# A change to a kernel

A Trainium2 kernel in raw Bass. Each change is traced through the code before it is run; then its result is given, and at the end why.

## The inputs

From the reference program:

~~~python
kernel_name = 'mk_flamingo_gated_d1_seqx_r8_662c69'
~~~

The reference program's inputs, by name, type and shape:

~~~text
x: float32 [16, 128, 256]
ctx_2048: float32 [16, 128, 256]
g_xattn: float32 [1]
g_ffn: float32 [1]
L0_xattn_Wq: float32 [256, 256]
L0_xattn_bq: float32 [256]
L0_xattn_Wkv: float32 [256, 512]
L0_xattn_bkv: float32 [512]
L0_xattn_Wp: float32 [256, 256]
L0_xattn_bp: float32 [256]
L0_ffn_router_w: float32 [32, 256]
L0_ffn_expert_bias: float32 [32]
L0_ffn_gate_w: float32 [32, 128, 256]
L0_ffn_up_w: float32 [32, 128, 256]
L0_ffn_down_w: float32 [32, 256, 128]
L0_ffn_shared_gate_w: float32 [128, 256]
L0_ffn_shared_up_w: float32 [128, 256]
L0_ffn_shared_down_w: float32 [256, 128]
~~~

## The kernel

This version passes the check below. Parts that the changes do not touch are left out, as marked.

~~~python
from contextlib import ExitStack
import numpy as np
import concourse.bass as bass
from concourse import mybir
ALU = mybir.AluOpType
ACT = mybir.ActivationFunctionType
AX = mybir.AxisListType
F32 = mybir.dt.float32
BF16 = mybir.dt.bfloat16
F16 = mybir.dt.float16
U8 = mybir.dt.uint8
U16 = mybir.dt.uint16
I32 = mybir.dt.int32
U32 = mybir.dt.uint32
P = 128
ROUND = 1.5 * 2.0 ** 23
OFFSET = 1024.0
class Stage:
    def __init__(self, sem, step=1):
        self.sem, self.step, self.count = sem, step, 0
    def mark(self, instruction):
        instruction.then_inc(self.sem, self.step)
        self.count += self.step
        return self.sem, self.count
class Engine:
    def __init__(self, eng):
        self.eng, self.seen = eng, {}
    def need(self, *steps):
        for step in steps:
            if step is None:
                continue
            sem, value = step
            if self.seen.get(id(sem), 0) < value:
                self.seen[id(sem)] = value
                self.eng.wait_ge(sem, value)
        return self.eng
def build(nc, io):
    T, D = io["x"].shape
    H, HD = 16, D // 16
    E, K = io["router_wT"].shape[1], 4
    I = io["experts"].shape[1] // (E + 1) // (3 * D // P)
    NT, C = T // P, D // P
    PAIRS = H // 2
    REGION = T + P
    NTILE = (T * K - E) // P + E
    BIG = float(2 ** 17)
    SENT = -3.0e38
    FE = 2 * C * I + D
    LN255 = float(np.log(np.float64(255.0)))
    with ExitStack() as ctx:
        scopes = [ctx]
        def sb(name, shape, dt=F32):
            return scopes[-1].enter_context(nc.sbuf_tensor(name, shape, dt))
        def open_scope():
            scopes.append(ExitStack())
        def close_scope():
            scopes.pop().close()
        def stage(name, step=1):
            return Stage(ctx.enter_context(nc.semaphore(name)), step)
# ... lines 60 to 66 left out
        eb = sb("eb", [1, E])
        bias_e = sb("bias_e", [P, E])
        x2T = sb("x2T", [P, C, T])
        before = sb("before", [P, P], BF16)
        ones_sq = sb("ones_sq", [P, P], BF16)
        region0 = sb("region0", [P, E])
        key0 = sb("key0", [P, E])
        iota_i = sb("iota_i", [P, E], I32)
        lane_i = sb("lane_i", [P, 1], I32)
        lane = sb("lane", [P, 1])
        token_i = sb("token_i", [P, NT], I32)
        token = sb("token", [P, NT])
        load = sb("load", [P, E], BF16)
        pos_f = sb("pos_f", [P, NT, K])
        pos_i = sb("pos_i", [P, NT, K], I32)
        pick = sb("pick", [P, NT, K, E], BF16)
        share = sb("share", [P, NT, K])
        ones = sb("ones", [1, P])
        ident = sb("ident", [P, P])
        ident_b = sb("ident_b", [P, P], BF16)
        gates = sb("gates", [P, 2])
        banks = ctx.enter_context(nc.psum_tensor("banks", [P, 8, 512], F32))
        open_scope()
        qT = sb("qT", [P, H, T], BF16)
        kT = sb("kT", [P, PAIRS, T], BF16)
        v_int = sb("v_int", [P, NT, D], BF16)
        v_corr = sb("v_corr", [P, NT // 2, D], F16)
        minus_offset = sb("minus_offset", [P, P], F16)
        sq = sb("sq", [P, NT, H])
        neg_sq = sb("neg_sq", [P, NT, H])
        open_scope()
        wq = sb("wq", [P, C, D])
# ... lines 99 to 132 left out
        pool.need((consts.sem, consts.count))
        consts.mark(nc.gpsimd.tensor_scalar(key0[:], region0[:], -1.0, BIG, ALU.mult, ALU.add))
        consts.mark(nc.gpsimd.affine_select(out=before[:], in_=ones_sq[:], compare_op=ALU.is_gt, fill=0.0,
                                            base=0, pattern=[[1, P]], channel_multiplier=-1))
# ... lines 137 to 144 left out
        def then(instruction):
            dve.need(chain.mark(instruction))
        root_s = stage("root_s")
        def inverse_root(out, var, tmp, y, n):
            then(nc.vector.tensor_scalar(tmp, var, 1e-5, None, ALU.add))
            act.need((chain.sem, chain.count))
            got = root_s.mark(nc.scalar.activation(y, tmp, ACT.Sqrt))
            dve.need(got)
            then(nc.vector.reciprocal(out, y))
            then(nc.vector.tensor_tensor(out, out, tmp, ALU.mult))
            then(nc.vector.tensor_tensor(out, out, y, ALU.add))
            then(nc.vector.tensor_scalar(out, out, 0.5, None, ALU.mult))
            then(nc.vector.reciprocal(out, out))
        stats = sb("stats", [P, NT, 6])
        mv = sb("mv", [P, NT, 2])
# ... lines 160 to 179 left out
        def bank(k):
            return banks[:, k, :]
# ... lines 182 to 219 left out
        buf4_free = [None, None]
        def heads(row, w, w0, src, src_steps, scale, dst, keep_scale, split, count):
            for g in range(NT // 2):
                k = 2 + g % 2
# ... lines 224 to 260 left out
                for n in range(2):
                    k2 = 4 + n
                    pe.need(step, free.get(k2))
                    tb = bank(k2).bitcast(BF16)
                    for pair in range(PAIRS):
# ... lines 266 to 279 left out
        k_ready = heads(1, wkv, 0, cT, [got_c] * 8, 1.0, kT, None, True, 0)
        q_ready = heads(0, wq, 0, xT, xT_steps, 0.25, qT, sq, False, 1)
        then(nc.vector.tensor_scalar(neg_sq[:], sq[:], -1.0, None, ALU.mult))
        vproj = stage("vproj")
        vout = stage("vout")
        for c in range(C):
            for t in range(T // 512):
                k = t % 2
                pe.need(free.get(k))
                for d in range(C):
                    ins = nc.tensor.matmul(bank(k), wkv[:, d, D + c * P:D + (c + 1) * P],
                                           cT[:, d, t * 512:(t + 1) * 512], start=(d == 0), stop=(d == C - 1))
                act.need(vproj.mark(ins), (turned.sem, turned.count))
                free[k] = vout.mark(nc.scalar.activation(vT[:, c, t * 512:(t + 1) * 512], bank(k), ACT.Identity,
                                                         bias=bv[:, c:c + 1]))
        dve.need((vout.sem, vout.count))
        vmax = sb("vmax", [P, C])
        sv = sb("sv", [P, C])
        rv = sb("rv", [P, C])
        vTi = xT[:].bitcast(BF16)[:, :, 0:T]
        then(nc.vector.tensor_reduce(vmax[:], vT, AX.X, ALU.max, apply_absolute_value=True))
        then(nc.vector.tensor_scalar(sv[:], vmax[:], 1.0 / 127.0, 1e-8, ALU.mult, ALU.max))
        then(nc.vector.reciprocal(rv[:], sv[:]))
        for c in range(C):
            ins = nc.vector.tensor_scalar(vT[:, c, :], vT[:, c, :], rv[:, c:c + 1], 127.0, ALU.mult, ALU.min)
        then(ins)
        then(nc.vector.tensor_scalar(vT, vT, -127.0, ROUND, ALU.max, ALU.add))
        ins = nc.vector.tensor_scalar(vTi, vT, ROUND, None, ALU.subtract)
        v_round = ready4.mark(ins)
        dve.need(got_l)
# ... lines 310 to 313 left out
        for g in range(NT // 4):
            k = 2 + g % 2
            pe.need(v_round, free.get(k))
            tb = bank(k).bitcast(BF16)
            for n in range(4):
# ... lines 319 to 330 left out
        for g in range(NT // 4):
            k = 2 + g % 2
            pe.need(free.get(k))
            for n in range(4):
                ins = nc.tensor.matmul(bank(k)[0:2, (n // 2) * D:(n // 2 + 1) * D], ones_b[:], v_int[:, 4 * g + n, :],
# ... lines 336 to 338 left out
            then(nc.vector.tensor_copy(vs_hi, sums))
            then(nc.vector.tensor_tensor(vs_lo, sums, vs_hi, ALU.subtract))
            free[k] = (chain.sem, chain.count)
            then(nc.vector.tensor_scalar(vs_lo, vs_lo, ident[0:2, 1:2], None, ALU.mult))
            then(nc.vector.scalar_tensor_tensor(out=v_corr[0:2, 2 * g:2 * g + 2, :].rearrange("p n d -> p (n d)"),
                                                in0=vs_hi, scalar=ident[0:2, 0:1], in1=vs_lo,
                                                op0=ALU.mult, op1=ALU.add))
        v_ready2 = (chain.sem, chain.count)
        close_scope()
        NB = 4
        NW = 3
        words = sb("words", [P, NW, T], U16)
        pT = sb("pT", [P, NB, NT, P], F16)
        MR = 8
        hmax = sb("hmax", [P, MR, 4])
        htwo = sb("htwo", [P, MR, 2])
        nb_t = sb("nb_t", [P, MR, 1])
        nbias = sb("nbias", [P, MR, 1])
        psums = sb("psums", [P, NT, H, 2])
        norm = sb("norm", [P, NT, H])
        pool.need(q_ready, k_ready, v_ready, wp_scaled, v_ready2)
        filled = consts.mark(nc.gpsimd.memset(words[:], 0x6400))
        heads_out = xn
        s_mm, s_max, s_two, s_neg, s_bias, s_exp = (stage(n) for n in ("s_mm", "s_max", "s_two", "s_neg", "s_bias", "s_exp"))
        s_sc, s_pv = stage("s_sc"), stage("s_pv")
        s_turn = [stage(f"s_turn{n}", 16) for n in range(NB)]
        U = NT * H
        scored, maxd, scored2, expd, turnd, pvd, biasd, normd = ({} for _ in range(8))
        bytes_of = words[:].bitcast(U8).rearrange("p b (t two) -> p b t two", two=2)
        word_f16 = words[:].bitcast(F16)
        def score(out, u, k0):
            t, h = divmod(u, H)
            return nc.tensor.matmul(out, qT[:, h, t * P:(t + 1) * P], kT[:, h // 2, k0:k0 + 512], start=True, stop=True)
        def do_scores_max(u, m):
            j = 4 * u + m
            pe.need(k_ready, q_ready, maxd.get(j - 2), free.get(j % 2))
            scored[j] = s_mm.mark(score(bank(j % 2), u, m * 512))
        def do_max(u, m):
            j = 4 * u + m
            dve.need(scored[j], biasd.get(u - MR))
            maxd[j] = s_max.mark(nc.vector.tensor_reduce(hmax[:, u % MR, m:m + 1], bank(j % 2), AX.X, ALU.max))
        def do_bias(u):
            t, h = divmod(u, H)
            r = u % MR
            pool.need(maxd[4 * u + 3], expd.get(2 * (u - MR) + 1), q_ready)
            pool.need(s_two.mark(nc.gpsimd.tensor_scalar(htwo[:, r, :], hmax[:, r, 0:2], hmax[:, r, 2:3],
                                                         hmax[:, r, 3:4], ALU.max, ALU.max)))
            pool.need(s_neg.mark(nc.gpsimd.tensor_scalar(nb_t[:, r, :], htwo[:, r, 0:1], htwo[:, r, 1:2],
                                                         neg_sq[:, t, h:h + 1], ALU.max, ALU.mult)))
            biasd[u] = s_bias.mark(nc.gpsimd.tensor_scalar(nbias[:, r, :], nb_t[:, r, :], LN255, None, ALU.add))
        def do_scores_exp(u, half):
            j = 2 * u + half
            pe.need(expd.get(j - 2), free.get(3 + 2 * (j % 2)), free.get(4 + 2 * (j % 2)))
            for m in range(2):
                ins = score(bank(3 + 2 * (j % 2) + m), u, (2 * half + m) * 512)
            scored2[j] = s_sc.mark(ins)
        def do_exp(u, half):
            t, h = divmod(u, H)
            j = 2 * u + half
            b0 = 3 + 2 * (j % 2)
            act.need(scored2[j], biasd[u], filled, turnd.get(u - NW))
            expd[j] = s_exp.mark(nc.scalar.activation(
                bytes_of[:, u % NW, half * (T // 2):(half + 1) * (T // 2), 0:1],
                banks[:, b0:b0 + 2, :].rearrange("p m (n o) -> p (m n) o", o=1), ACT.Exp,
                bias=nbias[:, u % MR, :], scale=sq[:, t, h:h + 1], accum_out=psums[:, t, h, half:half + 1]))
        def do_turn(u):
            sp.need(expd[2 * u + 1], pvd.get(u - NB))
            turnd[u] = s_turn[u % NB].mark(nc.sync.dma_start_transpose(pT[:, u % NB, :, :], word_f16[:, u % NW, :]))
        def do_pv(u, half):
            t, h = divmod(u, H)
            cols = slice(h * HD, (h + 1) * HD)
            pe.need(turnd[u], v_ready, v_ready2, normd.get(t - 1))
            for kt in range(half * NT // 2, (half + 1) * NT // 2):
                ins = nc.tensor.matmul(bank(7)[:, cols], pT[:, u % NB, kt, :], v_int[:, kt, cols],
                                       start=(kt == 0), stop=(kt == NT - 1))
                if kt % 2 == 0:
                    nc.tensor.matmul(bank(7)[:, cols], minus_offset[:], v_corr[:, kt // 2, cols], start=False, stop=False)
            step = s_pv.mark(ins)
            if half == 1:
                pvd[u] = step
        by = {name: stage(f"by_{name}") for name in ("pe", "dve", "act", "pool")}
        queue = {"pe": pe, "dve": dve, "act": act, "pool": pool}
        def does(name, instruction):
            return by[name].mark(instruction)
        hT_t = sb("hT_t", [P, C, P])
        stat = sb("stat", [P, 6])
        mean_var = sb("mean_var", [P, 2])
        small = sb("small", [P, 8])
        logit = sb("logit", [P, E])
        w1, w2, w3, w4 = (sb(f"w{n}", [P, E]) for n in range(1, 5))
        score_e = sb("score_e", [P, E])
        choose = sb("choose", [P, E + 8])
        chosen = sb("chosen", [P, E + 8])
        top = sb("top", [P, 8])
        top4 = sb("top4", [P, 8])
        keys = sb("keys", [P, E])
        top_keys = sb("top_keys", [P, 8])
        mask = sb("mask", [P, E])
        mask_b = sb("mask_b", [P, E], BF16)
        prob = sb("prob", [P, E])
        picked = sb("picked", [P, K, E])
        consts.mark(nc.gpsimd.memset(choose[:], SENT))
        fillers = consts.mark(nc.gpsimd.memset(top4[:], SENT))
        st_x = stage("st_x", 16)
        st_xn = stage("st_xn", 16)
        post_bank = bank(2)
        half_a, half_b = post_bank[:, 0:D], post_bank[:, D:2 * D]
        def do_norm_scale(t):
            n = norm[:, t, :]
            pool.need(expd[2 * (t * H + H - 1) + 1])
            dve.need(does("pool", nc.gpsimd.tensor_tensor(n, psums[:, t, :, 0], psums[:, t, :, 1], ALU.add)))
            pool.need(does("dve", nc.vector.reciprocal(n, n)))
            normd[t] = does("pool", nc.gpsimd.tensor_scalar(n, n, 1e-8, None, ALU.max))
        def do_norm(t):
            dve.need(normd[t], pvd[t * H + H - 1])
            normd[t] = does("dve", nc.vector.tensor_tensor(
                heads_out[:, t, :].rearrange("p (h d) -> p h d", h=H), bank(7)[:, 0:D].rearrange("p (h d) -> p h d", h=H),
                norm[:, t, :].unsqueeze(2).broadcast_to([P, H, HD]), ALU.mult))
        def finished(t):
            def inverse_root_step(x, y, t1):
                pool.need(does("pool", nc.gpsimd.tensor_tensor(t1, y, y, ALU.mult)))
                pool.need(does("pool", nc.gpsimd.tensor_tensor(t1, t1, x, ALU.mult)))
                yield
                pool.need(does("pool", nc.gpsimd.tensor_scalar(t1, t1, -0.5, 1.5, ALU.mult, ALU.add)))
                pool.need(does("pool", nc.gpsimd.tensor_tensor(y, y, t1, ALU.mult)))
                yield
            def inverse_root_of(x, y, t1, x_step):
                dve.need(x_step)
                a = does("dve", nc.vector.tensor_scalar(y.bitcast(I32), x.bitcast(I32), 1, None, ALU.arith_shift_right))
                yield
                pool.need(a)
                pool.need(does("pool", nc.gpsimd.tensor_scalar(y.bitcast(I32), y.bitcast(I32), -1.0, float(0x5f3759df),
                                                               ALU.mult, ALU.add)))
                for _ in range(3):
                    yield from inverse_root_step(x, y, t1)
            pe.need(normd[t], free.get(2), by_now("dve"), by_now("pool"), by_now("act"))
            for c in range(C):
                ins = nc.tensor.transpose(half_a[:, c * P:(c + 1) * P], heads_out[:, t, c * P:(c + 1) * P], ident[:])
# ... lines 477 to 487 left out
            xt = x_sb[:, t, :]
            a = does("dve", nc.vector.scalar_tensor_tensor(out=xt, in0=half_a, scalar=gates[:, 0:1], in1=xt,
                                                           op0=ALU.mult, op1=ALU.add))
            yield
# ... lines 492 to 496 left out
            yield
            v, r, t1 = small[:, 0:1], small[:, 1:2], small[:, 2:3]
            pool.need(a)
            a = does("pool", nc.gpsimd.tensor_scalar(v, mean_var[:, 1:2], 1e-5, None, ALU.add))
            yield
            yield from inverse_root_of(v, r, t1, a)
            dve.need(by_now("pool"))
            a = does("dve", nc.vector.tensor_scalar(xn[:, t, :], xt, mean_var[:, 0:1], r, ALU.subtract, ALU.mult))
            yield
            sp.need(a)
# ... lines 507 to 512 left out
            act.need(a)
            ts = slice(t * P, (t + 1) * P)
            a = x2T_ready[t] = does("act", nc.scalar.copy(x2T[:, :, ts], half_a.rearrange("p (c t) -> p c t", c=C)))
            yield
            pe.need(a)
# ... lines 518 to 524 left out
            dve.need(a)
            a = does("dve", nc.vector.scalar_tensor_tensor(out=w1[:], in0=logit[:], scalar=-1.0, in1=logit[:],
                                                           op0=ALU.mult, op1=ALU.min))
            yield
            act.need(a)
            a = does("act", nc.scalar.activation(w2[:], w1[:], ACT.Exp))
            yield
            pool.need(a)
            a = does("pool", nc.gpsimd.tensor_scalar(w3[:], w2[:], 2.0, None, ALU.add))
            yield
            dve.need(a)
            a = does("dve", nc.vector.reciprocal(w3[:], w3[:]))
            yield
            pool.need(a)
            pool.need(does("pool", nc.gpsimd.tensor_tensor(w3[:], w3[:], w2[:], ALU.mult)))
            pool.need(does("pool", nc.gpsimd.tensor_tensor(w4[:], w3[:], w3[:], ALU.mult)))
            yield
            pool.need(does("pool", nc.gpsimd.tensor_scalar(w1[:], w4[:], 1 / 15, 1 / 13, ALU.mult, ALU.add)))
            for m in (11, 9, 7, 5, 3, 1):
                pool.need(does("pool", nc.gpsimd.tensor_tensor(w1[:], w1[:], w4[:], ALU.mult)))
                pool.need(does("pool", nc.gpsimd.tensor_scalar(w1[:], w1[:], 1 / m, None, ALU.add)))
                yield
            pool.need(does("pool", nc.gpsimd.tensor_tensor(w1[:], w1[:], w3[:], ALU.mult)))
            pool.need(does("pool", nc.gpsimd.tensor_scalar(w1[:], w1[:], 2.0, None, ALU.mult)))
            yield
            pool.need(does("pool", nc.gpsimd.tensor_scalar(w2[:], logit[:], 0.0, None, ALU.max)))
            a = does("pool", nc.gpsimd.tensor_tensor(w1[:], w1[:], w2[:], ALU.add))
            yield
            yield from inverse_root_of(w1[:], w2[:], w4[:], a)
            pool.need(does("pool", nc.gpsimd.tensor_tensor(score_e[:], w2[:], w1[:], ALU.mult)))
            pool.need(fillers, gate_step)
            a = does("pool", nc.gpsimd.tensor_tensor(choose[:, 0:E], score_e[:], bias_e[:], ALU.add))
            yield
            dve.need(a)
            a = does("dve", nc.vector.max(top[:], choose[:]))
            yield
            pool.need(a)
            a = does("pool", nc.gpsimd.tensor_copy(top4[:, 0:K], top[:, 0:K]))
            yield
            dve.need(a)
            a = does("dve", nc.vector.match_replace(chosen[:], top4[:], choose[:], SENT))
            yield
            pool.need(a)
            pool.need(does("pool", nc.gpsimd.tensor_scalar(mask[:], chosen[:, 0:E], SENT, None, ALU.is_equal)))
            marked = does("pool", nc.gpsimd.tensor_copy(mask_b[:], mask[:]))
            a = does("pool", nc.gpsimd.tensor_tensor(prob[:], mask[:], score_e[:], ALU.mult))
            yield
            pe.need(marked)
            nc.tensor.matmul(half_b[:, 0:E], before[:], mask_b[:], start=True, stop=False)
            ranked = does("pe", nc.tensor.matmul(half_b[:, 0:E], ones_sq[:], load[:], start=False, stop=True))
            dve.need(a)
            b = does("dve", nc.vector.tensor_reduce(small[:, 4:5], prob[:], AX.X, ALU.add))
            yield
            dve.need(ranked)
            a = does("dve", nc.vector.scalar_tensor_tensor(out=keys[:], in0=half_b[:, 0:E], scalar=-1.0, in1=key0[:],
                                                           op0=ALU.mult, op1=ALU.add))
            pool.need(b)
            b = does("pool", nc.gpsimd.tensor_scalar(small[:, 4:5], small[:, 4:5], 1e-20, None, ALU.add))
            yield
            dve.need(b)
            b = does("dve", nc.vector.reciprocal(small[:, 5:6], small[:, 4:5]))
            pool.need(a, ranked)
            a = does("pool", nc.gpsimd.tensor_tensor(keys[:], keys[:], mask[:], ALU.mult))
            does("pool", nc.gpsimd.tensor_tensor(load[:], load[:], mask_b[:], ALU.add))
            yield
            dve.need(a)
            top_key = does("dve", nc.vector.max(top_keys[:], keys[:]))
            pool.need(b)
            pool.need(does("pool", nc.gpsimd.tensor_scalar(small[:, 5:6], small[:, 5:6], 0.5, gates[:, 1:2],
                                                           ALU.mult, ALU.mult)))
            does("pool", nc.gpsimd.tensor_scalar(prob[:], prob[:], small[:, 5:6], None, ALU.mult))
            yield
            pool.need(top_key)
            pool.need(does("pool", nc.gpsimd.tensor_scalar(pos_f[:, t, :], top_keys[:, 0:K], -1.0, BIG, ALU.mult, ALU.add)))
            a = does("pool", nc.gpsimd.tensor_copy(pos_i[:, t, :], pos_f[:, t, :]))
            yield
            pool.need(a, slots_clear)
            for k in range(K):
                st_x.mark(nc.gpsimd.indirect_dma_start(
                    out=io["slots"], out_offset=bass.IndirectOffsetOnAxis(ap=pos_i[:, t, k:k + 1].bitcast(U32), axis=0),
                    in_=token[:, t:t + 1], in_offset=None))
                yield
            for k in range(K):
                pool.need(does("pool", nc.gpsimd.tensor_scalar(pick[:, t, k, :], keys[:], top_keys[:, k:k + 1], None,
                                                               ALU.is_equal)))
                a = does("pool", nc.gpsimd.tensor_tensor(picked[:, k, :], pick[:, t, k, :], prob[:], ALU.mult))
                yield
            dve.need(a)
            share_ready[t] = does("dve", nc.vector.tensor_reduce(share[:, t, :], picked[:], AX.X, ALU.add))
        def by_now(name):
            return by[name].sem, by[name].count
        x2T_ready, share_ready = {}, {}
        tiles_open = []
        def advance():
            for g in list(tiles_open[:1]):
                if next(g, "over") == "over":
                    tiles_open.remove(g)
        LAG_X, LAG_V = 2, 5
        for i in range(U + LAG_V):
            a, v = i - LAG_X, i - LAG_V
            for half in range(2):
                if i < U:
                    do_scores_max(i, 2 * half)
                    do_max(i, 2 * half)
                if 0 <= a < U:
                    do_scores_exp(a, half)
                    do_exp(a, half)
                advance()
                if i < U:
                    do_scores_max(i, 2 * half + 1)
                    do_max(i, 2 * half + 1)
                if v >= 0:
                    do_pv(v, half)
                if v >= 0 and v % H == H - 1:
                    do_norm_scale(v // H) if half == 0 else do_norm(v // H)
                if half == 0:
                    advance()
            if i < U:
                do_bias(i)
            if 0 <= a < U:
                do_turn(a)
            if v >= 0 and v % H == H - 1:
                tiles_open.append(finished(v // H))
            advance()
        while tiles_open:
            advance()
        close_scope()
        open_scope()
        over = (by_now("pe"), by_now("dve"), by_now("act"), by_now("pool"), expd[2 * U - 1])
        for k in range(8):
            free[k] = None
        W = sb("W", [P, E + 1, FE])
# ... lines 657 to 687 left out
        then(nc.vector.tensor_scalar(tmp[:], count[:], float(P - 1), 1.0 / P, ALU.add, ALU.mult))
        then(nc.vector.tensor_scalar(tmp[:], tmp[:], 0.5 - 0.5 / P, ROUND, ALU.subtract, ALU.add))
        then(nc.vector.tensor_scalar(ntile[:], tmp[:], ROUND, None, ALU.subtract))
        then(nc.vector.tensor_copy(ends[0][:], ntile[:]))
        step, q = 1, 0
# ... lines 693 to 699 left out
        then(nc.vector.tensor_scalar(le[:], end[:], tile_no[:], None, ALU.is_le))
        then(nc.vector.tensor_reduce(e_t[:], le[:], AX.X, ALU.add))
        then(nc.vector.tensor_tensor(tmp[:], le[:], end[:], ALU.mult))
        then(nc.vector.tensor_reduce(s1[:, 1:2], tmp[:], AX.X, ALU.max))
        then(nc.vector.tensor_scalar(first[:], tile_no[:], s1[:, 1:2], None, ALU.subtract))
        then(nc.vector.tensor_scalar(s1[:, 0:1], e_t[:], float(REGION // P), None, ALU.mult))
        then(nc.vector.tensor_scalar(first_i[:], first[:], s1[:, 0:1], None, ALU.add))
# ... lines 707 to 712 left out
            in_offset=bass.IndirectOffsetOnAxis(ap=first_i[:, 0:1].bitcast(U32), axis=0)))
        pe.need((chain.sem, chain.count))
        a = does("pe", nc.tensor.matmul(bank(1)[:, 0:P], ones_f[:], spread[:], start=True, stop=True))
        dve.need(a)
        then(nc.vector.tensor_copy(expert_i[:], bank(1)[0:1, 0:P]))
        expert_ready = (chain.sem, chain.count)
        pe.need(got_list)
        a = does("pe", nc.tensor.transpose(bank(0)[:, 0:P], lists[:], ident[:]))
        dve.need(a)
        then(nc.vector.tensor_copy(rows_i[:], bank(0)[:, 0:P]))
        rows_ready = (chain.sem, chain.count)
        shift = sb("shift", [P, E])
        moved = sb("moved", [P, NT * K, E])
        y_f = sb("y_f", [P, NT * K])
        y_i = sb("y_i", [P, NT * K], I32)
        then(nc.vector.tensor_tensor(shift[:], end[:], ntile[:], ALU.subtract))
        then(nc.vector.tensor_scalar(shift[:], shift[:], float(P), None, ALU.mult))
        then(nc.vector.tensor_tensor(shift[:], shift[:], region0[:], ALU.subtract))
        then(nc.vector.tensor_tensor(moved[:], pick[:].rearrange("p n k e -> p (n k) e"),
                                     shift[:].unsqueeze(1).broadcast_to([P, NT * K, E]), ALU.mult))
        then(nc.vector.tensor_reduce(y_f[:], moved[:], AX.X, ALU.add))
        then(nc.vector.tensor_tensor(y_f[:], y_f[:], pos_f[:].rearrange("p n k -> p (n k)"), ALU.add))
        then(nc.vector.tensor_copy(y_i[:], y_f[:]))
        y_ready = (chain.sem, chain.count)
        J = NT + NTILE
        NX = 3
        xg = sb("xg", [P, NX, D])
        xgT = sb("xgT", [P, 2, C, P])
        gu = sb("gu", [P, 2, 2 * I])
        th = sb("th", [P, 2, I])
        hid = sb("hid", [P, 2, I])
        hidT = sb("hidT", [I, 2, P])
        NY = 3
        y_sb = sb("y_sb", [P, NY, D])
        half_gate = sb("half_gate", [P, 1])
        then(nc.vector.tensor_scalar(half_gate[:], gates[:, 1:2], 0.5, None, ALU.mult))
        ld_xg = [stage(f"ld_xg{n}", 16) for n in range(NX)]
        st_y = [stage(f"st_y{n}", 16) for n in range(NY)]
# ... lines 751 to 755 left out
        def mark(name, j, ins):
            done[name][j] = st[name].mark(ins)
        def fetch(j):
            if j >= NT:
                g = j - NT
                pool.need(done["t_turn"].get(j - NX))
                fetched[j] = ld_xg[g % NX].mark(nc.gpsimd.indirect_dma_start(
                    out=xg[:, g % NX, :], out_offset=None, in_=io["x_norm"],
                    in_offset=bass.IndirectOffsetOnAxis(ap=rows_i[:, g:g + 1].bitcast(U32), axis=0)))
        def turn_rows(j):
            if j >= NT:
                pe.need(fetched[j], done["t_copy"].get(j - 2))
                for c in range(C):
                    ins = nc.tensor.transpose(bank(j % 2)[:, c * P:(c + 1) * P], xg[:, (j - NT) % NX, c * P:(c + 1) * P], ident[:])
                mark("t_turn", j, ins)
                act.need(done["t_turn"][j], done["t_gu"].get(j - 2))
                mark("t_copy", j, nc.scalar.copy(xgT[:, j % 2].rearrange("p c t -> p (c t)"), bank(j % 2)[:, 0:D]))
        def weights(j):
            if j < NT:
                pe.need(got_shared)
                return E
            pe.need(got_exp, expert_ready)
            return nc.tensor.value_load(expert_i[0:1, j - NT:j - NT + 1], min_val=0, max_val=E - 1)
        def gate_up(j, e):
            pe.need(done["t_clip"].get(j - 2), done["t_copy"].get(j) if j >= NT else x2T_ready[j])
            src = x2T[:, :, j * P:(j + 1) * P] if j < NT else xgT[:, j % 2]
            for c in range(C):
                w = W[:, bass.ds(e, 1), c * 2 * I:(c + 1) * 2 * I].rearrange("p o f -> p (o f)")
                ins = nc.tensor.matmul(bank(2 + j % 2)[:, 0:2 * I], src[:, c, :], w, start=(c == 0), stop=(c == C - 1))
            mark("t_gu", j, ins)
        def hidden(j):
            q = j % 2
            dve.need(done["t_gu"][j], done["t_hid"].get(j - 2), done["t_tanh"].get(j - 2))
            mark("t_clip", j, nc.vector.tensor_scalar(gu[:, q, :], bank(2 + q)[:, 0:2 * I], 7.0, -7.0, ALU.min, ALU.max))
            act.need(done["t_clip"][j], done["t_gate"].get(j - 2))
            mark("t_tanh", j, nc.scalar.activation(th[:, q, :], gu[:, q, 0:I], ACT.Tanh, scale=0.5))
        def hidden2(j):
            q = j % 2
            dve.need(done["t_tanh"][j], done["t_hturn"].get(j - 2), done["t_clip"][j])
            mark("t_gate", j, nc.vector.scalar_tensor_tensor(out=hid[:, q, :], in0=th[:, q, :], scalar=1.0,
                                                             in1=gu[:, q, 0:I], op0=ALU.add, op1=ALU.mult))
            dve.need(done["t_gate"][j])
            mark("t_hid", j, nc.vector.tensor_tensor(hid[:, q, :], hid[:, q, :], gu[:, q, I:2 * I], ALU.mult))
        def turn_hidden(j):
            q = j % 2
            pe.need(done["t_hid"][j], done["t_hcopy"].get(j - 2))
            mark("t_hturn", j, nc.tensor.transpose(bank(4 + q)[:, 0:P], hid[:, q, :], ident[:]))
        def copy_hidden(j):
            q = j % 2
            dve.need(done["t_hturn"][j], done["t_down"].get(j - 2))
            mark("t_hcopy", j, nc.vector.tensor_copy(hidT[:, q, :], bank(4 + q)[:, 0:P]))
        def down(j, e):
            q = j % 2
            pe.need(done["t_hcopy"][j], done["t_out"].get(j - 2))
            w = W[:, bass.ds(e, 1), 2 * C * I:FE].rearrange("p o f -> p (o f)")
            mark("t_down", j, nc.tensor.matmul(bank(6 + q)[:, 0:D], hidT[:, q, :], w, start=True, stop=True))
        def finish(j):
# ... lines 813 to 819 left out
            g = j - NT
            act.need(done["t_down"][j], stored.get(j - NY))
            mark("t_out", j, nc.scalar.copy(y_sb[:, g % NY, :], bank(6 + q)[:, 0:D]))
            sp.need(done["t_out"][j])
# ... lines 824 to 827 left out
        for i in range(J + 4):
            if i < J:
                turn_rows(i)
                if i + NX < J and i >= NT:
                    fetch(i + NX)
            if 0 <= i - 4:
# ... lines 834 to 839 left out
                experts_of[i - 1] = weights(i - 1)
                gate_up(i - 1, experts_of[i - 1])
                hidden(i - 1)
            if 0 <= i - 2 < J:
                hidden2(i - 2)
        NG = 8
        yg = sb("yg", [P, NG, D])
        ld_yg = [stage(f"ld_yg{n}", 16) for n in range(NG)]
        s_acc = stage("s_acc")
        st_o = stage("st_o", 16)
        acc = []
        pool.need(y_ready, *(stored[j] for j in range(J - NY, J)))
        dve.need(share_ready[NT - 1])
        for m in range(NT * K):
            t, k = divmod(m, K)
            pool.need(acc[m - NG] if m >= NG else None)
            got = ld_yg[m % NG].mark(nc.gpsimd.indirect_dma_start(
                out=yg[:, m % NG, :], out_offset=None, in_=io["y_rows"],
                in_offset=bass.IndirectOffsetOnAxis(ap=y_i[:, m:m + 1].bitcast(U32), axis=0)))
            dve.need(got, acc[-1] if acc else None)
            acc.append(s_acc.mark(nc.vector.scalar_tensor_tensor(out=x_sb[:, t, :], in0=yg[:, m % NG, :],
                                                                 scalar=share[:, t, k:k + 1], in1=x_sb[:, t, :],
                                                                 op0=ALU.mult, op1=ALU.add)))
            if k == K - 1:
                sp.need(acc[-1])
# ... lines 865 to 867 left out
def kernel(x, ctx_2048, g_xattn, g_ffn, L0_xattn_Wq, L0_xattn_bq, L0_xattn_Wkv, L0_xattn_bkv, L0_xattn_Wp,
# ... lines 869 to 873 left out
    D = x.shape[-1]
# ... lines 875 to 895 left out
    io = {k: nc.dram_tensor(f"in_{k}", a.shape, mybir.dt.from_np(a.dtype), kind="ExternalInput").ap()
          for k, a in arrays.items()}
    T = arrays["x"].shape[0]
    io["out"] = nc.dram_tensor("out_y", (T, D), F32, kind="ExternalOutput").ap()
    E, K = arrays["router_wT"].shape[1], 4
    io["slots"] = nc.dram_tensor("slots", (E * (T + 128), 1), F32, kind="Internal").ap()
    io["x_norm"] = nc.dram_tensor("x_norm", (T, D), F32, kind="Internal").ap()
    io["y_rows"] = nc.dram_tensor("y_rows", (((T * K - E) // 128 + E) * 128, D), F32, kind="Internal").ap()
# ... lines 904 to 907 left out
~~~

## The check

Each version is built for the chip and then run in the instruction-level simulator with its race detector on. The run must end, and the outputs must be finite and agree with the reference within bounds. A version can fail by a data race, a semaphore race, a deadlock, NaN or inf, wrong values, a read of memory that it has not written, or a refusal by the build. The simulator fills memory that was never written with NaN and refuses most reads of bytes that still belong to an earlier tile.

## Change 1, to the kernel above

~~~diff
--- before.py
+++ after.py
@@ -77,9 +77,10 @@
         token_i = sb("token_i", [P, NT], I32)
         token = sb("token", [P, NT])
         load = sb("load", [P, E], BF16)
-        pos_f = sb("pos_f", [P, NT, K])
         pos_i = sb("pos_i", [P, NT, K], I32)
-        pick = sb("pick", [P, NT, K, E], BF16)
+        score_e = sb("score_e", [P, NT, E])
+        keys = sb("keys", [P, NT, E])
+        top_keys = sb("top_keys", [P, NT, 8])
         share = sb("share", [P, NT, K])
         ones = sb("ones", [1, P])
         ident = sb("ident", [P, P])
@@ -352,8 +353,8 @@
         MR = 8
         hmax = sb("hmax", [P, MR, 4])
         htwo = sb("htwo", [P, MR, 2])
-        nb_t = sb("nb_t", [P, MR, 1])
-        nbias = sb("nbias", [P, MR, 1])
+        nb_t = sb("nb_t", [P, MR])
+        nbias = sb("nbias", [P, MR])
         psums = sb("psums", [P, NT, H, 2])
         norm = sb("norm", [P, NT, H])
         pool.need(q_ready, k_ready, v_ready, wp_scaled, v_ready2)
@@ -380,12 +381,12 @@
         def do_bias(u):
             t, h = divmod(u, H)
             r = u % MR
-            pool.need(maxd[4 * u + 3], expd.get(2 * (u - MR) + 1), q_ready)
-            pool.need(s_two.mark(nc.gpsimd.tensor_scalar(htwo[:, r, :], hmax[:, r, 0:2], hmax[:, r, 2:3],
-                                                         hmax[:, r, 3:4], ALU.max, ALU.max)))
-            pool.need(s_neg.mark(nc.gpsimd.tensor_scalar(nb_t[:, r, :], htwo[:, r, 0:1], htwo[:, r, 1:2],
-                                                         neg_sq[:, t, h:h + 1], ALU.max, ALU.mult)))
-            biasd[u] = s_bias.mark(nc.gpsimd.tensor_scalar(nbias[:, r, :], nb_t[:, r, :], LN255, None, ALU.add))
+            two = slice(r, r + 2)
+            pool.need(maxd[4 * u + 7], expd.get(2 * (u + 1 - MR) + 1), q_ready)
+            pool.need(s_two.mark(nc.gpsimd.tensor_tensor(htwo[:, two, :], hmax[:, two, 0:2], hmax[:, two, 2:4], ALU.max)))
+            pool.need(s_neg.mark(nc.gpsimd.tensor_tensor(nb_t[:, two], htwo[:, two, 0], htwo[:, two, 1], ALU.max)))
+            pool.need(s_neg.mark(nc.gpsimd.tensor_tensor(nb_t[:, two], nb_t[:, two], neg_sq[:, t, h:h + 2], ALU.mult)))
+            biasd[u] = biasd[u + 1] = s_bias.mark(nc.gpsimd.tensor_scalar(nbias[:, two], nb_t[:, two], LN255, None, ALU.add))
         def do_scores_exp(u, half):
             j = 2 * u + half
             pe.need(expd.get(j - 2), free.get(3 + 2 * (j % 2)), free.get(4 + 2 * (j % 2)))
@@ -400,7 +401,7 @@
             expd[j] = s_exp.mark(nc.scalar.activation(
                 bytes_of[:, u % NW, half * (T // 2):(half + 1) * (T // 2), 0:1],
                 banks[:, b0:b0 + 2, :].rearrange("p m (n o) -> p (m n) o", o=1), ACT.Exp,
-                bias=nbias[:, u % MR, :], scale=sq[:, t, h:h + 1], accum_out=psums[:, t, h, half:half + 1]))
+                bias=nbias[:, u % MR:u % MR + 1], scale=sq[:, t, h:h + 1], accum_out=psums[:, t, h, half:half + 1]))
         def do_turn(u):
             sp.need(expd[2 * u + 1], pvd.get(u - NB))
             turnd[u] = s_turn[u % NB].mark(nc.sync.dma_start_transpose(pT[:, u % NB, :, :], word_f16[:, u % NW, :]))
@@ -426,17 +427,11 @@
         small = sb("small", [P, 8])
         logit = sb("logit", [P, E])
         w1, w2, w3, w4 = (sb(f"w{n}", [P, E]) for n in range(1, 5))
-        score_e = sb("score_e", [P, E])
         choose = sb("choose", [P, E + 8])
         chosen = sb("chosen", [P, E + 8])
         top = sb("top", [P, 8])
         top4 = sb("top4", [P, 8])
-        keys = sb("keys", [P, E])
-        top_keys = sb("top_keys", [P, 8])
-        mask = sb("mask", [P, E])
         mask_b = sb("mask_b", [P, E], BF16)
-        prob = sb("prob", [P, E])
-        picked = sb("picked", [P, K, E])
         consts.mark(nc.gpsimd.memset(choose[:], SENT))
         fillers = consts.mark(nc.gpsimd.memset(top4[:], SENT))
         st_x = stage("st_x", 16)
@@ -551,9 +546,9 @@
             a = does("pool", nc.gpsimd.tensor_tensor(w1[:], w1[:], w2[:], ALU.add))
             yield
             yield from inverse_root_of(w1[:], w2[:], w4[:], a)
-            pool.need(does("pool", nc.gpsimd.tensor_tensor(score_e[:], w2[:], w1[:], ALU.mult)))
+            pool.need(does("pool", nc.gpsimd.tensor_tensor(score_e[:, t, :], w2[:], w1[:], ALU.mult)))
             pool.need(fillers, gate_step)
-            a = does("pool", nc.gpsimd.tensor_tensor(choose[:, 0:E], score_e[:], bias_e[:], ALU.add))
+            a = does("pool", nc.gpsimd.tensor_tensor(choose[:, 0:E], score_e[:, t, :], bias_e[:], ALU.add))
             yield
             dve.need(a)
             a = does("dve", nc.vector.max(top[:], choose[:]))
@@ -565,38 +560,25 @@
             a = does("dve", nc.vector.match_replace(chosen[:], top4[:], choose[:], SENT))
             yield
             pool.need(a)
-            pool.need(does("pool", nc.gpsimd.tensor_scalar(mask[:], chosen[:, 0:E], SENT, None, ALU.is_equal)))
-            marked = does("pool", nc.gpsimd.tensor_copy(mask_b[:], mask[:]))
-            a = does("pool", nc.gpsimd.tensor_tensor(prob[:], mask[:], score_e[:], ALU.mult))
-            yield
-            pe.need(marked)
+            a = does("pool", nc.gpsimd.tensor_scalar(mask_b[:], chosen[:, 0:E], SENT, None, ALU.is_equal))
+            yield
+            pe.need(a)
             nc.tensor.matmul(half_b[:, 0:E], before[:], mask_b[:], start=True, stop=False)
             ranked = does("pe", nc.tensor.matmul(half_b[:, 0:E], ones_sq[:], load[:], start=False, stop=True))
+            yield
+            dve.need(ranked)
+            a = does("dve", nc.vector.scalar_tensor_tensor(out=keys[:, t, :], in0=half_b[:, 0:E], scalar=-1.0,
+                                                           in1=key0[:], op0=ALU.mult, op1=ALU.add))
+            yield
+            pool.need(a, ranked)
+            a = does("pool", nc.gpsimd.tensor_tensor(keys[:, t, :], keys[:, t, :], mask_b[:], ALU.mult))
+            does("pool", nc.gpsimd.tensor_tensor(load[:], load[:], mask_b[:], ALU.add))
+            yield
             dve.need(a)
-            b = does("dve", nc.vector.tensor_reduce(small[:, 4:5], prob[:], AX.X, ALU.add))
-            yield
-            dve.need(ranked)
-            a = does("dve", nc.vector.scalar_tensor_tensor(out=keys[:], in0=half_b[:, 0:E], scalar=-1.0, in1=key0[:],
-                                                           op0=ALU.mult, op1=ALU.add))
-            pool.need(b)
-            b = does("pool", nc.gpsimd.tensor_scalar(small[:, 4:5], small[:, 4:5], 1e-20, None, ALU.add))
-            yield
-            dve.need(b)
-            b = does("dve", nc.vector.reciprocal(small[:, 5:6], small[:, 4:5]))
-            pool.need(a, ranked)
-            a = does("pool", nc.gpsimd.tensor_tensor(keys[:], keys[:], mask[:], ALU.mult))
-            does("pool", nc.gpsimd.tensor_tensor(load[:], load[:], mask_b[:], ALU.add))
-            yield
-            dve.need(a)
-            top_key = does("dve", nc.vector.max(top_keys[:], keys[:]))
-            pool.need(b)
-            pool.need(does("pool", nc.gpsimd.tensor_scalar(small[:, 5:6], small[:, 5:6], 0.5, gates[:, 1:2],
-                                                           ALU.mult, ALU.mult)))
-            does("pool", nc.gpsimd.tensor_scalar(prob[:], prob[:], small[:, 5:6], None, ALU.mult))
-            yield
-            pool.need(top_key)
-            pool.need(does("pool", nc.gpsimd.tensor_scalar(pos_f[:, t, :], top_keys[:, 0:K], -1.0, BIG, ALU.mult, ALU.add)))
-            a = does("pool", nc.gpsimd.tensor_copy(pos_i[:, t, :], pos_f[:, t, :]))
+            a = does("dve", nc.vector.max(top_keys[:, t, :], keys[:, t, :]))
+            yield
+            pool.need(a)
+            a = does("pool", nc.gpsimd.tensor_scalar(pos_i[:, t, :], top_keys[:, t, 0:K], -1.0, BIG, ALU.mult, ALU.add))
             yield
             pool.need(a, slots_clear)
             for k in range(K):
@@ -604,22 +586,16 @@
                     out=io["slots"], out_offset=bass.IndirectOffsetOnAxis(ap=pos_i[:, t, k:k + 1].bitcast(U32), axis=0),
                     in_=token[:, t:t + 1], in_offset=None))
                 yield
-            for k in range(K):
-                pool.need(does("pool", nc.gpsimd.tensor_scalar(pick[:, t, k, :], keys[:], top_keys[:, k:k + 1], None,
-                                                               ALU.is_equal)))
-                a = does("pool", nc.gpsimd.tensor_tensor(picked[:, k, :], pick[:, t, k, :], prob[:], ALU.mult))
                 yield
-            dve.need(a)
-            share_ready[t] = does("dve", nc.vector.tensor_reduce(share[:, t, :], picked[:], AX.X, ALU.add))
         def by_now(name):
             return by[name].sem, by[name].count
-        x2T_ready, share_ready = {}, {}
+        x2T_ready = {}
         tiles_open = []
         def advance():
             for g in list(tiles_open[:1]):
                 if next(g, "over") == "over":
                     tiles_open.remove(g)
-        LAG_X, LAG_V = 2, 5
+        LAG_X, LAG_V = 3, 6
         for i in range(U + LAG_V):
             a, v = i - LAG_X, i - LAG_V
             for half in range(2):
@@ -639,8 +615,8 @@
                     do_norm_scale(v // H) if half == 0 else do_norm(v // H)
                 if half == 0:
                     advance()
-            if i < U:
-                do_bias(i)
+            if i < U and i % 2 == 1:
+                do_bias(i - 1)
             if 0 <= a < U:
                 do_turn(a)
             if v >= 0 and v % H == H - 1:
@@ -722,18 +698,36 @@
         then(nc.vector.tensor_copy(rows_i[:], bank(0)[:, 0:P]))
         rows_ready = (chain.sem, chain.count)
         shift = sb("shift", [P, E])
-        moved = sb("moved", [P, NT * K, E])
-        y_f = sb("y_f", [P, NT * K])
+        pick = sb("pick", [P, NT, K, E])
+        moved = sb("moved", [P, NT, K, E])
+        weight = sb("weight", [P, NT, E])
+        total = sb("total", [P, NT])
+        y_f = sb("y_f", [P, NT, K])
         y_i = sb("y_i", [P, NT * K], I32)
+        over_k = [P, NT, K, E]
+        top_k = top_keys[:, :, 0:K]
         then(nc.vector.tensor_tensor(shift[:], end[:], ntile[:], ALU.subtract))
         then(nc.vector.tensor_scalar(shift[:], shift[:], float(P), None, ALU.mult))
         then(nc.vector.tensor_tensor(shift[:], shift[:], region0[:], ALU.subtract))
-        then(nc.vector.tensor_tensor(moved[:], pick[:].rearrange("p n k e -> p (n k) e"),
+        then(nc.vector.tensor_tensor(pick[:], keys[:].unsqueeze(2).broadcast_to(over_k),
+                                     top_k.unsqueeze(3).broadcast_to(over_k), ALU.is_equal))
+        then(nc.vector.tensor_tensor(moved[:].rearrange("p n k e -> p (n k) e"), pick[:].rearrange("p n k e -> p (n k) e"),
                                      shift[:].unsqueeze(1).broadcast_to([P, NT * K, E]), ALU.mult))
         then(nc.vector.tensor_reduce(y_f[:], moved[:], AX.X, ALU.add))
-        then(nc.vector.tensor_tensor(y_f[:], y_f[:], pos_f[:].rearrange("p n k -> p (n k)"), ALU.add))
-        then(nc.vector.tensor_copy(y_i[:], y_f[:]))
+        then(nc.vector.tensor_tensor(y_f[:], y_f[:], top_k, ALU.subtract))
+        then(nc.vector.tensor_scalar(y_i[:], y_f[:].rearrange("p n k -> p (n k)"), BIG, None, ALU.add))
         y_ready = (chain.sem, chain.count)
+        def weigh():
+            then(nc.vector.tensor_scalar(weight[:], keys[:], 0.0, None, ALU.is_gt))
+            then(nc.vector.tensor_tensor(weight[:], weight[:], score_e[:], ALU.mult))
+            then(nc.vector.tensor_reduce(total[:], weight[:], AX.X, ALU.add))
+            then(nc.vector.tensor_scalar(total[:], total[:], 1e-20, None, ALU.add))
+            then(nc.vector.reciprocal(total[:], total[:]))
+            then(nc.vector.tensor_scalar(total[:], total[:], 0.5, gates[:, 1:2], ALU.mult, ALU.mult))
+            then(nc.vector.tensor_tensor(weight[:], weight[:], total[:].unsqueeze(2).broadcast_to([P, NT, E]), ALU.mult))
+            then(nc.vector.tensor_tensor(moved[:], pick[:], weight[:].unsqueeze(2).broadcast_to(over_k), ALU.mult))
+            then(nc.vector.tensor_reduce(share[:], moved[:], AX.X, ALU.add))
+        weigh()
         J = NT + NTILE
         NX = 3
         xg = sb("xg", [P, NX, D])
@@ -849,7 +843,6 @@
         st_o = stage("st_o", 16)
         acc = []
         pool.need(y_ready, *(stored[j] for j in range(J - NY, J)))
-        dve.need(share_ready[NT - 1])
         for m in range(NT * K):
             t, k = divmod(m, K)
             pool.need(acc[m - NG] if m >= NG else None)
~~~

### Trace

1. The diff in order.
   - Outer scope: `pos_f` and the bf16 `pick` go. `score_e`, `keys` [P, NT, E] and `top_keys` [P, NT, 8] arrive.
   - `nb_t` and `nbias` become [P, MR].
   - `do_bias` handles heads u and u+1, using semaphores s_two, s_neg (twice) and s_bias.
   - `do_exp` takes its bias from `nbias[:, u % MR:u % MR + 1]`.
   - The per-tile `score_e`, `keys`, `top_keys`, `mask`, `prob` and `picked` go.
   - `finished`: the mask is written straight to `mask_b`, `pos_i` comes straight from `top_keys`, and share and pick are removed.
   - LAG_X, LAG_V go from 2, 5 to 3, 6. `do_bias(i - 1)` runs on odd i.
   - Last scope: f32 `pick`, `moved`, `weight`, `total`, 3-D `y_f` and `weigh()`.
   - The `share_ready` wait goes.

2. Does `biasd` exist and hold when `do_exp` asks for it? `score` runs 512 columns for each of m = 0..3, so T = 2048, NT = 16, U = 256. `do_bias(0)` is issued at the end of i = 1 and sets entries 0 and 1. At i = 3, a = 0 uses entry 0. At i = 4, a = 1 uses entry 1. At i = 5, a = 2 uses entry 2, set at i = 3. The last pair, u = 254, is set at i = 255, and a = 255 arrives at i = 258. Every entry precedes its use.

3. Are the maxima complete? `maxd[4 * u + 7]` is head u+1, m = 3: for u = 0 that is index 7. s_max is counted by one queue in order, so it covers indices 0..7. Odd i runs both halves before the bias call. The result is max(h0,h2) against max(h1,h3), the same maximum of four, then times `neg_sq[:, t, h:h + 2]`. With u even, h ≤ 14, so both columns lie in one tile. Shapes are [P,2,2] and then [P,2], all SBUF, which Pool may access.

4. Slot reuse for the pair. r is 0, 2, 4 or 6, so the slice ends at 8 at most. `nbias` slots for u = 8 were last read by exp of heads 0 and 1. The wait is `expd.get(2 * (u + 1 - MR) + 1)` = expd[3], head 1 half 1, and ACT order covers head 0. At i = 9 the exps issued reach head 6, so the entry exists. For u = 6 the key is -1, absent, and rightly so. `hmax` slot 0 is overwritten by `do_max(8, 0)`, which waits `biasd.get(0)`; that follows both reads. `nb_t` is updated in place only after the first s_neg mark is awaited. Each pair holds.

5. Do the longer lags break the rings? At i = 20: exp 17, turn 17, pv 14. Turn 17 needs pvd[13], issued at i = 19. Exp 17 needs turnd[14], issued at i = 17. pv 14 needs turnd[14]. The difference between the lags is still 3. The last trip is i = 261, v = 255, which reaches `do_norm(15)` and appends `finished(15)`; the while loop drains it. Every wait names an instruction already issued in program order, so no cycle can form.

6. `mask_b`: can Pool overwrite it while PE or Pool still reads it? In tile t, `pool.need(a, ranked)` follows the PE reads. The load addition is not awaited at once, but tile t+1 awaits later marks of the same Pool counter before writing `mask_b`, and those counts include it. `pe.need(a)` in tile t+1 names a still later Pool count, so `load` is settled too. The wait on `marked` is replaced by one on the actual writer.

7. PSUM bank 2: `ranked` writes half_b, and DVE reads it after `dve.need(ranked)`. The next `finished` starts with `by_now("dve")`, and only the first open generator advances. The extra yields add no access. The start flag clears bits over the bank, not the data, as the Trainium skill's PSUM page states, and no accumulation group is open beside it.

8. Operands in the router. `is_equal` to a bf16 output on Pool was used for the old `pick`. keys times `mask_b` mixes f32 and bf16, as `pick` times `prob` did. `pos_i` = -key + 131072 is an exact integer in fp32, so the direct int32 output matches the old copy. `top_keys[:, t, 0:K]` has four columns, as does the `pos_i` slice. Closed.

9. Late `keys`, `top_keys`, `score_e`: who wrote them, and is the DVE read ordered? Each tile writes its own t slice, so all 16 are filled. Tile 15's `dve.need(a)` before max covers the Pool writes of `keys` and the earlier `score_e`. `top_keys` is DVE's own write; the DRAIN does not order that, and the page warns of it. Pool awaits the max before the scatters, then issues the list load; PE waits `got_list`, transposes, and DVE waits for that before `rows_i`. The read of `top_k` follows that chain. These buffers are in the outer scope, so no later tile reuses their bytes.

10. Arithmetic of the late `pick`. keys [P,16,E] broadcast over K against top_k broadcast over E has three free dimensions, with steps (E,0,1) and (8,1,0). The tensor_tensor layout takes three 3-D patterns, partitions apart, per the Trainium skill's DVE operand page. Chosen keys are distinct and positive, others zero, so each of the four maxima matches one expert. `y_f` = shift - key, then + BIG, equals the old shift + pos_f, and all are integers below 2^24.

11. `weigh`: keys > 0 reproduces the mask. The sum, + 1e-20, reciprocal, 0.5 * gate and product follow the old order. `moved` is reused only after the `y_f` reduction, which `then` awaits. `share` is written by an awaited DVE step before the final accumulation, so the missing `share_ready` wait leaves nothing open. `total`, `weight` and `y_f` are each written before being read.

12. Space. Outer: +64E +64E + 512 against -256 -128E, so +256 bytes per partition. The attention scope loses small tiles. The last scope gains 256E for `pick`, 64E for `weight` and 64 bytes for `total`. Several tiles are unprinted, so no total can be formed; the final phase no longer holds the 64 KiB `qT` or the 32 KiB `kT`. The growth in the first phase is small.

13. Weighing. No fault was found. The riskiest new access is the DVE read of `top_keys` and `keys` across all tiles, closed by `pe.need(got_list)` with the following `dve.need(a)`, and by the tile-15 wait before max. Next is the paired `nbias` write, closed by the wait on `expd.get(2 * (u + 1 - MR) + 1)`. What remains is unseen space and use of the removed names in unprinted lines. The forecast is a pass.

Verdict before the run: it passes the check (chance of passing: 85 in 100).

### Result

The version was refused by the build.

~~~text
AssertionError: tensor_tensor on nc.gpsimd: max with in0 dt.float32, in1 dt.float32 and out dt.float32 has no Pool-engine datapath: with a floating-point out the Pool engine runs only pow, or add, subtract and mult on floating-point inputs (neuron-cc: NCC_IBIR766 "the Pool engine only supports pow/add/subtract/mult for float TensorTensor", or NCC_IXCG966 / NCC_IXCG083 when in0 is a 32- or 64-bit integer); use nc.vector.tensor_tensor
  line 897, in kernel: build(nc, io)
  line 619, in build: do_bias(i - 1)
  line 386, in do_bias: pool.need(s_two.mark(nc.gpsimd.tensor_tensor(htwo[:, two, :], hmax[:, two, 0:2], hmax[:, two, 2:4], ALU.max)))
~~~

## Trying a fix

The message refuses `tensor_tensor` on `nc.gpsimd` with `max` and float32 in0, in1 and out: with a floating-point out, Pool runs only pow, add, subtract and mult. It names the `s_two` line of `do_bias`, reached from `do_bias(i - 1)`. The old version took its maxima with `tensor_scalar`, whose [P, 1] scalars serve one head. Pairing the heads made both operands tensors and set the fault off. The next line, the first `s_neg`, has the same float `max` and would be refused next; the mult and the final `tensor_scalar` may stay.

A repair has to supply the maximum of four columns for both heads without that form. DVE already writes `hmax`, so one `tensor_reduce` there replaces both lines and keeps the pair; two per-head `tensor_scalar` calls on Pool would undo it.

~~~diff
--- before.py
+++ after.py
@@ -383,7 +383,7 @@
             r = u % MR
             two = slice(r, r + 2)
-            pool.need(maxd[4 * u + 7], expd.get(2 * (u + 1 - MR) + 1), q_ready)
-            pool.need(s_two.mark(nc.gpsimd.tensor_tensor(htwo[:, two, :], hmax[:, two, 0:2], hmax[:, two, 2:4], ALU.max)))
-            pool.need(s_neg.mark(nc.gpsimd.tensor_tensor(nb_t[:, two], htwo[:, two, 0], htwo[:, two, 1], ALU.max)))
+            dve.need(maxd[4 * u + 7], biasd.get(u - MR))
+            pool.need(expd.get(2 * (u + 1 - MR) + 1), q_ready)
+            pool.need(s_two.mark(nc.vector.tensor_reduce(nb_t[:, two], hmax[:, two, :], AX.X, ALU.max)))
             pool.need(s_neg.mark(nc.gpsimd.tensor_tensor(nb_t[:, two], nb_t[:, two], neg_sq[:, t, h:h + 2], ALU.mult)))
             biasd[u] = biasd[u + 1] = s_bias.mark(nc.gpsimd.tensor_scalar(nbias[:, two], nb_t[:, two], LN255, None, ALU.add))
~~~

No float `max` `tensor_tensor` is left on Pool. DVE waits for `maxd[4 * u + 7]` before reading `hmax`, and for `biasd.get(u - MR)` before overwriting `nb_t`; Pool waits for `s_two` before the mult. A later `do_max` waits for `biasd`, which follows the reduction, so no cycle forms. `htwo` stays allocated but unused, so the repair adds no space. What remains is a refusal hidden so far, the broadcast `pick` operands or the unseen space total. A pass is likelier. Chance of passing: 83 in 100.

The patched version passed the check.

The run confirms that the build takes the pair's maximum from one DVE `tensor_reduce` and that the results agree; the patched version was not run on a chip. The patch cures the fault. The repeated `biasd.get(u - MR)` wait adds no order, since `do_max(u, 0)` on DVE already made it. It gives up taking the maxima on Pool. `htwo` is now unused in the printed lines, so its `sb` line could go.

## Why change 1 failed

What decides the case is the pairing of engine, instruction, operation and dtypes, as the build's message gives it: `max` with a floating-point output has no Pool `tensor_tensor` form. Before the change, the `tensor_scalar` form protected these lines, with [P, 1] columns as its other operands. The rule concerns `tensor_tensor`, so the kernel built. In `do_bias` the patched version leaves Pool only the mult and the added constant.

On a chip. The build refuses this version, so no program exists and nothing reaches a chip.

The trace in hindsight. Step 3 went wrong. It checked the shapes and the arithmetic of the two max lines and ended with "all SBUF, which Pool may access". That tests the memory and not the operation: whether Pool has max for a float `tensor_tensor` was left unasked. The diff shows the move from `tensor_scalar(..., ALU.max, ALU.max)` to `tensor_tensor(..., ALU.max)`, while each printed Pool `tensor_tensor` of the passing kernel uses `ALU.mult` or `ALU.add`. Max was a new pairing, and that was the cue.

Step 8 did look at operations on Pool, but only those of the router, where `is_equal` is a `tensor_scalar` and the products use mult. Step 13 named ordering risks as the riskiest new accesses and left out the new pair of engine and operation. The counts in steps 2, 4, 5 and 12 hold on recount; they do not bear on this refusal.

To carry over. When a change brings in a Pool `tensor_tensor`, whether new or made from a `tensor_scalar`, check the ALU operation against what Pool runs for that instruction and output dtype: with a floating-point output only pow, or add, subtract and mult on floating-point inputs. An operation accepted in the `tensor_scalar` form, such as max, is not thereby accepted in the other.
